# A change to a kernel

A Trainium2 kernel in raw Bass. Each change is traced through the code before it is run; then its result is given, and at the end why.

## The inputs

From the reference program:

~~~python
kernel_name = 'mk_seq_postln_d2_jaxref_r8_9fff14'
~~~

The reference program's inputs, by name, type and shape:

~~~text
L0_attn_q: float32 [2, 1024, 128]
L0_attn_Wq: float32 [128, 128]
L0_attn_Wk: float32 [128, 128]
L0_attn_Wv: float32 [128, 128]
L0_attn_Wo: float32 [128, 128]
L0_attn_gamma: float32 [16]
L0_ffn_gate_w: float32 [64, 128]
L0_ffn_gate_bias: float32 [64]
L0_ffn_Wg: float32 [64, 88, 128]
L0_ffn_Wu: float32 [64, 88, 128]
L0_ffn_Wd: float32 [64, 128, 88]
L0_ffn_Sg: float32 [176, 128]
L0_ffn_Su: float32 [176, 128]
L0_ffn_Sd: float32 [128, 176]
L1_attn_W_q: float32 [128, 128]
L1_attn_W_k: float32 [128, 128]
L1_attn_W_v: float32 [128, 128]
L1_attn_W_o: float32 [128, 128]
L1_attn_W_down_kv: float32 [128, 32]
L1_attn_W_up_k: float32 [32, 128]
L1_attn_W_up_v: float32 [32, 128]
L1_ffn_Wfc_s: float32 [128, 512]
L1_ffn_bfc_s: float32 [512]
L1_ffn_Wproj_s: float32 [512, 128]
L1_ffn_bproj_s: float32 [128]
L1_ffn_Wr: float32 [128, 8]
L1_ffn_Wfc: float32 [8, 128, 512]
L1_ffn_bfc: float32 [8, 512]
L1_ffn_Wproj: float32 [8, 512, 128]
L1_ffn_bproj: float32 [8, 128]
~~~

## The kernel

This version passes the check below. Parts that the changes do not touch are left out, as marked.

~~~python
from contextlib import ExitStack
import numpy as np
import concourse.bass as bass
from concourse import mybir
F32 = mybir.dt.float32
F32R = mybir.dt.float32r
BF16 = mybir.dt.bfloat16
ALU = mybir.AluOpType
ACT = mybir.ActivationFunctionType
AX = mybir.AxisListType
B, S, E = 2, 1024, 128
TOK = B * S
P = 128
H, HD = 16, 8
HQ = 4
NQUAD = H // HQ
NIT = B * NQUAD
HP = P // HQ
KB = S // P
GW = 512
NG = TOK // GW
NPART = 3
# ... lines 23 to 32 left out
DL = 32
# ... lines 34 to 36 left out
class Sems:
    def __init__(self, nc, ctx):
        self.nc, self.ctx = nc, ctx
    def __call__(self, name):
        return self.ctx.enter_context(self.nc.semaphore(name))
# ... lines 42 to 44 left out
def sbuf(nc, ctx):
    return lambda name, shape, dt: ctx.enter_context(nc.sbuf_tensor(name, shape, dt))
def psum(nc, ctx):
    return lambda name, width=GW: ctx.enter_context(nc.psum_tensor(name, [P, width], F32))
def split3(dve, nc, done, n, parts, rest, src, ready=None):
# ... lines 50 to 57 left out
def project_l0(nc, X, wq, wk, headsel, QS, KS, QN, KN):
    with ExitStack() as ctx:
        sb, pb, sem = sbuf(nc, ctx), psum(nc, ctx), Sems(nc, ctx)
# ... lines 61 to 72 left out
        with nc.Block() as block:
# ... lines 74 to 108 left out
            def _(act):
                def group(g):
# ... lines 111 to 116 left out
                    nc.scalar.activation(k2[:], psK[:], ACT.Copy, scale=-2.0).then_inc(sq_ready, 1)
# ... lines 118 to 134 left out
TILES0 = [[(7, 0, 1024)], [(6, 0, 896), (0, 896, 128)], [(5, 0, 768), (1, 768, 256)],
          [(4, 0, 640), (2, 640, 384)], [(3, 0, 512)]]
WIDTH0 = [sum(r[2] for r in t) for t in TILES0]
def pieces(a, b, cut=GW):
    while a < b:
        e = min(b, (a // cut + 1) * cut)
        yield a, e
# ... lines 142 to 148 stand in the diff
    with ExitStack() as ctx:
        sb, pb, sem = sbuf(nc, ctx), psum(nc, ctx), Sems(nc, ctx)
        QP = [sb(f"a0_QP{s}", [P, HQ, S], BF16) for s in range(2)]
        KP = [sb(f"a0_KP{s}", [P, HQ, S], BF16) for s in range(2)]
# ... lines 153 to 159 stand in the diff
        pack_loaded = [sem(f"pack_loaded{s}") for s in range(2)]
        slot_set = [sem(f"slot_set{s}") for s in range(2)]
        gamma_loaded, gamma_ready = sem("gamma_loaded"), sem("gamma_ready")
        ring_filled, ring_read, clamped, masked, pv_done, out_read = (
            sem(n) for n in ("ring_filled", "ring_read", "clamped", "masked", "pv_done", "out_read"))
        def set_slot(eng, nc_eng, s):
            for n, (rows, value) in enumerate(((QP[s][64:96], 0.0), (QP[s][96:P], BF16_ONES),
                                               (KP[s][64:96], BF16_ONES), (KP[s][96:P], 0.0))):
                if n:
                    eng.wait_ge(slot_set[s], n)
                nc_eng.memset(rows.bitcast(F32), value).then_inc(slot_set[s], 1)
            eng.wait_ge(slot_set[s], 4)
        with nc.Block() as block:
            @block.sync
            def _(sp):
                sp.dma_start(gam[:], gamma.partition_broadcast(P)).then_inc(gamma_loaded, 16)
                def load(b, q, s):
                    tok, heads = bass.ds(b * S, S), bass.ds(q * HQ, HQ)
                    got = pack_loaded[s]
                    for r in range(NPART):
                        rows = slice(r * 24, r * 24 + 24)
                        sp.dma_start(QP[s][rows], QS[heads, :, :, tok].rearrange("h i d t -> (i d) h t")).then_inc(got, 16)
                        sp.dma_start(KP[s][rows], KS[heads, r:r + 3, :, tok].rearrange("h i d t -> (i d) h t")).then_inc(got, 16)
                    sp.dma_start(QP[s][PAIRS:PAIRS + 3], QN[heads, :, tok].rearrange("h i t -> i h t")).then_inc(got, 16)
                    sp.dma_start(KP[s][ONES_ROW:ONES_ROW + 3], KN[heads, :, tok].rearrange("h i t -> i h t")).then_inc(got, 16)
                    sp.dma_start(XB[s][:], x_dram[:, tok]).then_inc(got, 16)
                    sp.dma_start(WV[s][:], wv[bass.ds(q, 1)].rearrange("a e n -> (a e) n")).then_inc(got, 16)
# ... lines 187 to 195 left out
            def _(pool):
                set_slot(pool, nc.gpsimd, 1)
                def mask(it, T, s):
                    for j in range(HQ):
# ... lines 200 to 206 stand in the diff
                with pool.Fori(0, NIT // 2) as k:
                    for s in range(2):
                        for T in range(NT):
                            mask(k * 2 + s, T, s)
            @block.tensor
            def _(pe):
                def values(it, k, s):
                    pe.wait_ge(pack_loaded[s], k * LOADS + LOADS)
                    if not isinstance(it, int) or it > 0:
                        pe.wait_ge(ring_read, it * STEPS - RING + 1)
                    for kb in range(KB):
                        last = nc.tensor.matmul(ring[0][:, kb * P:(kb + 1) * P], XB[s][:, kb * P:(kb + 1) * P],
                                                WV[s][:], start=True, stop=True)
                    last.then_inc(ring_filled, 1)
                def scores(it, T, j, s):
                    n = 1 + T * HQ + j
                    if not isinstance(it, int) or it > 0 or n >= RING:
                        pe.wait_ge(ring_read, it * STEPS + (n - RING + 1))
                    for kb, c0, w in TILES0[T]:
                        for a, b in pieces(c0, c0 + w):
# ... lines 227 to 264 stand in the diff
                    for s in range(2):
                        pair(k * 2 + s, k, s, False)
                pair(NIT - 2, NIT // 2 - 1, 0, False)
                pair(NIT - 1, NIT // 2 - 1, 1, True)
            @block.scalar
            def _(act):
                act.wait_ge(gamma_ready, 3)
                def pair(it, b_quad, s, first):
                    act.wait_ge(ring_filled, it * STEPS + 1)
                    if not first:
                        act.wait_ge(pv_done, it * NT - NT)
                    nc.scalar.activation(V[s][:], ring[0][:], ACT.Copy).then_inc(ring_read, 1)
                    for T in range(NT):
# ... lines 278 to 288 stand in the diff
                with act.Fori(1, NIT // 2) as k:
                    for s in range(2):
                        pair(k * 2 + s, (k % 2) * 2 + s, s, False)
            @block.vector
            def _(dve):
                set_slot(dve, nc.vector, 0)
                dve.wait_ge(gamma_loaded, 16)
                nc.vector.tensor_scalar(ng[:], gam[:], -1.0 / float(np.sqrt(HD)), None, ALU.mult).then_inc(gamma_ready, 1)
                nc.vector.tensor_scalar(lo[:], gam[:], 0.0, None, ALU.is_lt).then_inc(gamma_ready, 1)
                dve.wait_ge(gamma_ready, 2)
                nc.vector.tensor_scalar(hi[:], lo[:], 3.0e38, 1.0, ALU.mult, ALU.add).then_inc(gamma_ready, 1)
                dve.wait_ge(gamma_ready, 3)
# ... lines 301 to 307 stand in the diff
                    dve.wait_ge(pv_done, it * NT + NT)
                    o = OALL[:, bass.ds(it, 1), :] if not isinstance(it, int) else OALL[:, it, :]
                    nc.vector.tensor_copy(o, OUT[:]).then_inc(out_read, 1)
# ... lines 311 to 317 stand in the diff
                with dve.Fori(1, NIT // 2) as k:
                    for s in range(2):
                        pair(k * 2 + s, (k % 2) * 2 + s, s, False)
                copy_out(NIT - 1)
def add_and_norm(nc, name, X, Y, consts, terms=None, loads=()):
    mean_of = consts["mean_of"]
    with ExitStack() as ctx:
        sb, pb, sem = sbuf(nc, ctx), psum(nc, ctx), Sems(nc, ctx)
# ... lines 326 to 329 left out
        first, var = [pb(f"{name}_mean{g}") for g in range(NG)], [pb(f"{name}_var{g}") for g in range(NG)]
        loaded, delta, y_ready, mean, centred, squared, variance, dev, inv, done, eps_set = (
            sem(f"{name}_{n}") for n in ("loaded", "delta", "y_ready", "mean", "centred", "squared", "variance",
                                     "dev", "inv", "done", "eps_set"))
        def grp(t, g):
            return t[:, g * GW:(g + 1) * GW]
        with nc.Block() as block:
            if loads:
                @block.sync
                def _(sp):
                    for tile, src in loads:
                        sp.dma_start(tile, src).then_inc(loaded, 16)
            @block.tensor
            def _(pe):
                if terms:
                    pe.wait_ge(loaded, 16 * len(loads))
                    for g in range(NG):
                        pairs = terms(g)
                        for n, (a, b) in enumerate(pairs):
                            last = nc.tensor.matmul(first[g][:], a, b, start=(n == 0), stop=(n == len(pairs) - 1))
                        last.then_inc(delta, 1)
                for g in range(NG):
                    if terms:
                        pe.wait_ge(y_ready, g + 1)
                    nc.tensor.matmul(first[g][:], mean_of[:], grp(Y, g), start=True, stop=True).then_inc(mean, 1)
                for g in range(NG):
                    pe.wait_ge(squared, g + 1)
                    nc.tensor.matmul(var[g][:], mean_of[:], Q[g][:], start=True, stop=True).then_inc(variance, 1)
            @block.vector
            def _(dve):
                nc.vector.memset(eps[:], EPS).then_inc(eps_set, 1)
                if terms:
                    for g in range(NG):
                        dve.wait_ge(delta, g + 1)
                        nc.vector.tensor_tensor(grp(Y, g), grp(X, g), first[g][:], ALU.add).then_inc(y_ready, 1)
                    dve.wait_ge(y_ready, NG)
                for g in range(NG):
                    dve.wait_ge(mean, g + 1)
                    nc.vector.tensor_tensor(C[g][:], grp(Y, g), first[g][:], ALU.subtract).then_inc(centred, 1)
                for g in range(NG):
# ... lines 370 to 372 left out
                    nc.vector.tensor_tensor(grp(X, g), C[g][:], Q[g][:], ALU.mult).then_inc(done, 1)
# ... lines 374 to 384 left out
def route_l0(nc, X, gate_w, gate_bias, earlier, consts, GT):
    with ExitStack() as ctx:
        sb, pb, sem = sbuf(nc, ctx), psum(nc, ctx), Sems(nc, ctx)
        W = sb("r0_W", [P, NE0], F32)
# ... lines 389 to 402 left out
        with nc.Block() as block:
# ... lines 404 to 409 left out
            def _(pe):
                pe.wait_ge(loaded, 48)
                for t in range(NT_TOK):
                    last = nc.tensor.matmul(psL[:, t * NE0:(t + 1) * NE0], X[:, t * P:(t + 1) * P], W[:],
# ... lines 414 to 416 left out
                for t in range(NT_TOK):
                    last = nc.tensor.transpose(psT[t // 4][:, (t % 4) * P:(t % 4 + 1) * P],
# ... lines 419 to 476 left out
def experts_l0(nc, X, Y, GT, w_chunks, sel_chunks):
    with ExitStack() as ctx:
        sb, pb, sem = sbuf(nc, ctx), psum(nc, ctx), Sems(nc, ctx)
# ... lines 480 to 486 left out
        T = [sb(f"e0_T{s}", [P, GW], F32) for s in range(2)]
# ... lines 488 to 499 left out
        with nc.Block() as block:
# ... lines 501 to 524 left out
            def _(pe):
# ... lines 526 to 529 left out
                def down(n, s, g, start=False):
                    pe.wait_ge(h_ready, n + 1)
                    nc.tensor.matmul(acc[g][:], RAW[s][:, 2, :], HT[g % 2][:], start=start, stop=True,
                                     skip_group_check=True).then_inc(down_done, 1)
# ... lines 534 to 599 left out
def project_l1(nc, X, weights, decays, QS, KS, LATD):
    with ExitStack() as ctx:
        sb, pb, sem = sbuf(nc, ctx), psum(nc, ctx), Sems(nc, ctx)
        W = {n: sb(f"p1_{n}", list(w.shape), F32) for n, w in weights.items()}
# ... lines 604 to 607 left out
        part = [[sb(f"p1_part{m}{i}", [P, GW], BF16) for i in range(NPART)] for m in range(2)]
# ... lines 609 to 615 left out
        with nc.Block() as block:
# ... lines 617 to 654 left out
            def _(act):
                def group(g):
# ... lines 657 to 663 left out
                    for w in range(NV + 1):
                        if w < NV:
# ... lines 666 to 670 left out
                            nc.scalar.activation(part[w % 2][0][:], val[w % 2][:], ACT.Copy).then_inc(act_part, 1)
                        if w:
                            wait(act, rest_done, g * NV + w)
                            nc.scalar.activation(part[(w - 1) % 2][1][:], rest[(w - 1) % 2][:], ACT.Copy).then_inc(act_part, 1)
# ... lines 675 to 680 left out
            def _(dve):
                dve.wait_ge(loaded, 16 * (len(weights) + 1))
                def group(g):
                    pos = bass.ds((g % 2) * GW, GW)
                    for w in range(NV + 1):
# ... lines 686 to 696 left out
                        if w:
# ... lines 698 to 704 left out
                            nc.vector.tensor_tensor(rest[v % 2][:], val[v % 2][:], part[v % 2][0][:], ALU.subtract).then_inc(rest_done, 1)
# ... lines 706 to 709 left out
            def _(pool):
                def group(g):
                    for w in range(NV):
                        wait(pool, act_part, g * 8 + P2[w])
                        nc.gpsimd.tensor_tensor(part[w % 2][2][:], rest[w % 2][:], part[w % 2][1][:], ALU.subtract).then_inc(last_part, 1)
                group(0)
                with pool.Fori(1, NG) as g:
                    group(g)
# ... lines 718 to 727 stand in the diff
        KP = [sb(f"a1_KP{s}", [P, 2, HQ, S], BF16) for s in range(SLOTS1)]
        LAT = [sb(f"a1_LAT{s}", [DL, S], F32) for s in range(SLOTS1)]
        WV = [sb(f"a1_WV{s}", [DL, P], F32) for s in range(SLOTS1)]
# ... lines 731 to 745 stand in the diff
        (cor_loaded, s_filled, s_read, m_filled, m_read, masked, pv_done, out_read, out_stored, neg_done, m_rows,
         v_set) = (sem(n) for n in ("cor_loaded", "s_filled", "s_read", "m_filled", "m_read", "masked", "pv_done",
                                    "out_read", "out_stored", "neg_done", "m_rows", "v_set"))
        def known(it):
            return isinstance(it, int)
        def score_cols(T):
            for a, b in pieces(0, T * P):
                yield a, b, T - 1, 0
            for a, b in pieces(T * P, S):
                yield a, b, T, 1
        def set_slot(eng, nc_eng, s):
            for n, (rows, value) in enumerate(((QP[s][64:96], 0.0), (QP[s][96:P], 0.0), (KP[s][64:96], BF16_ONES),
                                               (KP[s][96:P], 0.0))):
                if n:
                    eng.wait_ge(slot_set[s], n)
                nc_eng.memset(rows.bitcast(F32), value).then_inc(slot_set[s], 1)
            eng.wait_ge(slot_set[s], 4)
        with nc.Block() as block:
            @block.sync
            def _(sp):
                def load(b, q, s):
                    tok, heads = bass.ds(b * S, S), bass.ds(q * HQ, HQ)
                    got = pack_loaded[s]
                    for a in range(2):
                        for r in range(NPART):
                            rows = slice(r * 24, r * 24 + 24)
                            sp.dma_start(QP[s][rows, a], QS[a, heads, :, :, tok].rearrange("h i d t -> (i d) h t")).then_inc(got, 16)
                            sp.dma_start(KP[s][rows, a], KS[a, heads, r:r + 3, :, tok].rearrange("h i d t -> (i d) h t")).then_inc(got, 16)
                    sp.dma_start(LAT[s][:], LATD[:, tok]).then_inc(got, 16)
                    sp.dma_start(WV[s][:], upv[bass.ds(q, 1)].rearrange("a e n -> (a e) n")).then_inc(got, 16)
                def max_rows(it, s):
                    sp.wait_ge(m_read, it * MS + NM + 2)
                    for i in range(2):
                        for a in range(2):
                            sp.dma_start(QP[s][PAIRS + i:PAIRS + i + 1, a], MT[:, i, :]).then_inc(m_rows, 16)
# ... lines 781 to 783 left out
                sp.dma_start(COR[:], correct).then_inc(cor_loaded, 16)
                sp.dma_start(ID[:], ident16).then_inc(cor_loaded, 16)
                for s in range(SLOTS1):
# ... lines 787 to 790 left out
                def refill(it, b, q, s):
                    sp.wait_ge(s_read, it * NS + NS)
                    load(b, q, s)
                refill(0, 0, 3, 0)
                for it in range(1, NIT):
                    store(it - 1)
                    if it + 1 < NIT:
                        max_rows(it + 1, (it + 1) % SLOTS1)
                    if it + 3 < NIT:
                        refill(it, (it + 3) // NQUAD, (it + 3) % NQUAD, it % SLOTS1)
                store(NIT - 1)
                sp.wait_ge(out_stored, NIT * 16)
            @block.gpsimd
            def _(pool):
                set_slot(pool, nc.gpsimd, 1)
# ... lines 806 to 812 stand in the diff
                                last = nc.gpsimd.affine_select(out=d, in_=d, compare_op=ALU.is_ge, fill=0.0, base=0,
                                                               pattern=[[-1, P]], channel_multiplier=1)
                            if T < KB:
                                d = PR[T % 3][:, j, T * P:(T + 1) * P]
                                last = nc.gpsimd.affine_select(out=d, in_=d, compare_op=ALU.is_gt, fill=0.0, base=0,
                                                               pattern=[[1, P]], channel_multiplier=-1)
                            last.then_inc(masked, 1)
# ... lines 820 to 827 stand in the diff
                    t0 = half * GW
# ... lines 829 to 912 stand in the diff
                    for r in range(SLOTS1):
                        nxt = (r + 2) % SLOTS1
                        pe.wait_ge(pack_loaded[nxt], k * LOADS + LOADS * (1 + (r + 2) // SLOTS1))
                        pair(k * 3 + (r + 1), (r + 1) % SLOTS1, False)
                pair(NIT - 1, (NIT - 1) % SLOTS1, True)
            @block.scalar
# ... lines 919 to 946 stand in the diff
                    nc.vector.tensor_reduce(neg[:], hm, AX.X, ALU.max).then_inc(neg_done, 1)
                    dve.wait_ge(neg_done, it * 4 + 1)
                    nc.vector.tensor_scalar(neg[:], neg[:], -1.0, None, ALU.mult).then_inc(neg_done, 1)
                    dve.wait_ge(neg_done, it * 4 + 2)
                    nc.vector.tensor_copy(neg_part[:, 0, :], neg[:]).then_inc(neg_done, 1)
                    dve.wait_ge(neg_done, it * 4 + 3)
                    nc.vector.tensor_tensor(neg_part[:, 1, :], neg[:], neg_part[:, 0, :], ALU.subtract).then_inc(neg_done, 1)
                    if not known(it) or it > 0:
                        dve.wait_ge(m_rows, it * 64)
# ... lines 956 to 969 stand in the diff
                    if not known(it) or it > 0:
                        dve.wait_ge(out_stored, it * 16)
# ... lines 972 to 981 stand in the diff
                for s in range(SLOTS1):
                    nc.vector.memset(V[s][:], 0.0).then_inc(v_set, 1)
                dve.wait_ge(v_set, SLOTS1)
                for s in range(SLOTS1):
                    ones = V[s][:].rearrange("p (n c) -> p n c", c=HP)[:, :, HD:HD + 1]
                    nc.vector.memset(ones, 1.0).then_inc(v_set, 1)
                dve.wait_ge(v_set, 2 * SLOTS1)
# ... lines 989 to 995 stand in the diff
                    for r in range(SLOTS1):
                        pair(k * 3 + (r + 1), (r + 1) % SLOTS1, False, False)
                pair(NIT - 1, (NIT - 1) % SLOTS1, False, True)
                copy_out(NIT - 1)
def normalise(nc, OD, OALL, den_pick, consts):
    with ExitStack() as ctx:
        sb, pb, sem = sbuf(nc, ctx), psum(nc, ctx), Sems(nc, ctx)
        pick = sb("n_pick", [P, HQ], F32)
        rec = sb("n_rec", [P, NIT * KB, HQ], F32)
        psD = pb("n_psD")
        psB = [pb(f"n_psB{r}") for r in range(4)]
        loaded, pick_loaded, dens, inverse, spread, scaled = (
            sem(f"n_{n}") for n in ("loaded", "pick_loaded", "dens", "inverse", "spread", "scaled"))
        with nc.Block() as block:
# ... lines 1010 to 1015 left out
            def _(pe):
                pe.wait_ge(pick_loaded, 16)
                pe.wait_ge(loaded, 16 * NIT)
                for it in range(NIT):
                    for kb in range(KB):
                        n = it * KB + kb
                        last = nc.tensor.matmul(psD[:, n * HQ:(n + 1) * HQ], OALL[:, it, kb * P:(kb + 1) * P], pick[:],
                                                start=True, stop=True)
                last.then_inc(dens, 1)
                pe.wait_ge(inverse, 1)
                for u in range(2 * NIT):
                    if u >= 4:
                        pe.wait_ge(scaled, u - 3)
                    for n in range(4):
                        for j in range(HQ):
                            col = rec[:, u * 4 + n, j:j + 1].to_broadcast([P, HP])
                            last = nc.tensor.matmul(psB[u % 4][j * HP:(j + 1) * HP, n * P:(n + 1) * P], col,
                                                    consts["ident"][:], start=True, stop=True)
                    last.then_inc(spread, 1)
            @block.vector
            def _(dve):
                dve.wait_ge(dens, 1)
                nc.vector.reciprocal(rec[:].rearrange("p n j -> p (n j)"), psD[:, 0:NIT * KB * HQ]).then_inc(inverse, 1)
# ... lines 1039 to 1044 left out
def route_l1(nc, X, wr, earlier, consts, GT):
    with ExitStack() as ctx:
        sb, pb, sem = sbuf(nc, ctx), psum(nc, ctx), Sems(nc, ctx)
        W = sb("r1_W", [P, NE1], F32)
# ... lines 1049 to 1057 left out
        with nc.Block() as block:
# ... lines 1059 to 1063 left out
            def _(pe):
                pe.wait_ge(loaded, 32)
                for t in range(NT_TOK):
                    last = nc.tensor.matmul(psL[:, t * NE1:(t + 1) * NE1], X[:, t * P:(t + 1) * P], W[:], start=True, stop=True)
                last.then_inc(logits, 1)
                pe.wait_ge(copied, 2)
                for t in range(NT_TOK):
                    last = nc.tensor.transpose(psT[t // 4][0:2 * G1, (t % 4) * P:(t % 4 + 1) * P],
# ... lines 1072 to 1117 left out
def experts_l1(nc, X, Y, GT, w_experts, sel_experts, bias_fc, bias_proj):
    NX = NE1 + 1
    SE = NG * CH1
    with ExitStack() as ctx:
        sb, pb, sem = sbuf(nc, ctx), psum(nc, ctx), Sems(nc, ctx)
# ... lines 1123 to 1140 left out
        with nc.Block() as block:
# ... lines 1142 to 1171 left out
            def _(pe):
                def down(n, s, i):
                    g, c = i // CH1, i % CH1
                    pe.wait_ge(h_ready, n + 1)
                    nc.tensor.matmul(acc[g][:], RAW[s][:, 1, c * P:(c + 1) * P], HT[i % 2][:], start=False, stop=True,
                                     skip_group_check=True).then_inc(down_done, 1)
# ... lines 1178 to 1244 left out
def build(nc, a, out):
    q0 = nc.dram_tensor("q0_parts", (H, NPART, HD, TOK), BF16).ap()
# ... lines 1247 to 1249 left out
    q1 = nc.dram_tensor("q1_parts", (2, H, NPART, HD, TOK), BF16).ap()
# ... lines 1251 to 1253 left out
    with ExitStack() as ctx:
        sb = sbuf(nc, ctx)
        X = sb("X", [P, TOK], F32)
# ... lines 1257 to 1265 left out
        def output_terms(quads, OALL):
            def terms(g):
                b, half = g // 2, g % 2
# ... lines 1269 to 1271 left out
        with ExitStack() as part:
            OALL = sbuf(nc, part)("OALL0", [P, NIT, S], F32)
# ... lines 1274 to 1283 left out
        with ExitStack() as part:
            OALL = sbuf(nc, part)("OALL1", [P, NIT, S], F32)
# ... lines 1286 to 1316 left out
    rows = np.arange(CH0 * P)
    sel0[CHS + rows // P, :, rows // I0, rows % P] = 1
    first = np.concatenate([w["L1_ffn_Wfc"], w["L1_ffn_Wfc_s"][None]])
    second = np.concatenate([w["L1_ffn_Wproj"], w["L1_ffn_Wproj_s"][None]])
    second = second.reshape(NE1 + 1, CH1, P, P).transpose(0, 2, 1, 3).reshape(NE1 + 1, P, HID)
# ... lines 1322 to 1328 left out
    scale = E ** -0.5
    decays = np.stack([scale * np.exp(pos), scale * np.exp(-pos), np.exp(-pos), np.exp(pos)])
    correct = np.ones((P, 896))
    row, col = np.arange(P)[:, None], np.arange(P)[None, :]
# ... lines 1333 to 1360 left out
~~~

## The check

Each version is built for the chip and then run in the instruction-level simulator with its race detector on. The run must end, and the outputs must be finite and agree with the reference within bounds. A version can fail by a data race, a semaphore race, a deadlock, NaN or inf, wrong values, a read of memory that it has not written, or a refusal by the build. The simulator fills memory that was never written with NaN and refuses most reads of bytes that still belong to an earlier tile.

## Change 1, to the kernel above

~~~diff
--- before.py
+++ after.py
@@ -142,7 +142,7 @@
         a = e
 def attention_l0(nc, x_dram, wv, gamma, QS, KS, QN, KN, OALL):
     NT = len(TILES0)
-    RING = 3
+    RING, LAG = 3, 2
     STEPS = 1 + NT * HQ
     LOADS = (3 + 3 + 2 + 2) * 16
     assert STEPS % RING == 0
@@ -153,7 +153,7 @@
         XB = [sb(f"a0_XB{s}", [P, S], F32) for s in range(2)]
         WV = [sb(f"a0_WV{s}", [P, P], F32) for s in range(2)]
         V = [sb(f"a0_V{s}", [P, S], F32) for s in range(2)]
-        PR = [sb(f"a0_PR{s}", [P, HQ, S], F32) for s in range(2)]
+        PR = [sb(f"a0_PR{T}", [P, HQ, S], F32) for T in range(NT)]
         gam, ng, lo, hi = (sb(f"a0_{n}", [P, H], F32) for n in ("gam", "ng", "lo", "hi"))
         ring = [pb(f"a0_ring{r}", S) for r in range(RING)]
         OUT = pb("a0_OUT", S)
@@ -200,7 +200,7 @@
                         pool.wait_ge(clamped, it * (NT * HQ) + (T * HQ + j + 1))
                         pool.nop(nofuse=True)
                         for kb, c0, n in TILES0[T]:
-                            d = PR[(s * NT + T) % 2][:, j, c0 + n - P:c0 + n]
+                            d = PR[T][:, j, c0 + n - P:c0 + n]
                             last = nc.gpsimd.affine_select(out=d, in_=d, compare_op=ALU.is_gt, fill=0.0, base=0,
                                                            pattern=[[-1, P]], channel_multiplier=1)
                         last.then_inc(masked, 1)
@@ -227,38 +227,41 @@
                             last = nc.tensor.matmul(ring[n % RING][:, a:b], KP[s][:, j, kb * P:(kb + 1) * P],
                                                     QP[s][:, j, a - c0:b - c0], start=True, stop=True)
                     last.then_inc(ring_filled, 1)
-                def weigh(it, T, s, half):
-                    if half == 0:
+                def weigh(it, T, s, quarter):
+                    if quarter == 0:
                         pe.wait_ge(masked, it * (NT * HQ) + (T + 1) * HQ)
                         if T == 0 and (not isinstance(it, int) or it > 0):
                             pe.wait_ge(out_read, it)
-                    parts = [(kb, c0, a, b) for kb, c0, w in TILES0[T] for a, b in pieces(0, w)]
-                    cut = (len(parts) + 1) // 2
-                    parts = parts[:cut] if half == 0 else parts[cut:]
-                    last = None
-                    for kb, c0, a, b in parts:
-                        for j in range(HQ):
-                            rows = slice(j * HP, (j + 1) * HP)
-                            last = nc.tensor.matmul(OUT[rows, a:b], V[s][:, kb * P + j * HP:kb * P + (j + 1) * HP],
-                                                    PR[(s * NT + T) % 2][:, j, c0 + a:c0 + b],
-                                                    start=(T == 0), stop=(T == NT - 1), skip_group_check=True)
-                    return last
+                    done = 0
+                    for kb, c0, w in TILES0[T]:
+                        for a, b in pieces(0, w, GW // 2):
+                            at, done = done, done + b - a
+                            if at // (GW // 2) != quarter:
+                                continue
+                            for j in range(HQ):
+                                rows = slice(j * HP, (j + 1) * HP)
+                                last = nc.tensor.matmul(OUT[rows, a:b], V[s][:, kb * P + j * HP:kb * P + (j + 1) * HP],
+                                                        PR[T][:, j, c0 + a:c0 + b], start=(T == 0 and a % GW == 0),
+                                                        stop=(T == NT - 1), skip_group_check=True)
+                    if quarter == (WIDTH0[T] - 1) // (GW // 2):
+                        last.then_inc(pv_done, 1)
                 def pair(it, k, s, last_pair):
-                    for T in range(1, NT + 1):
-                        ahead = T < NT or not last_pair
-                        if T == NT and ahead:
+                    for T in range(NT):
+                        ahead = T + LAG < NT or not last_pair
+                        if T + LAG == NT and ahead:
                             values(it + 1, k + s, 1 - s)
                         for j in range(HQ):
-                            if ahead:
-                                scores(it if T < NT else it + 1, T % NT, j, s if T < NT else 1 - s)
-                            if j == 2:
-                                first = weigh(it, T - 1, s, 0)
-                            if j == 3:
-                                second = weigh(it, T - 1, s, 1)
-                        (second or first).then_inc(pv_done, 1)
+                            if T + LAG < NT:
+                                scores(it, T + LAG, j, s)
+                            elif ahead:
+                                scores(it + 1, T + LAG - NT, j, 1 - s)
+                            for quarter in {0: (), 1: (), 2: (0, 1), 3: (2, 3)}[j] if T == 0 else (j,):
+                                if quarter <= (WIDTH0[T] - 1) // (GW // 2):
+                                    weigh(it, T, s, quarter)
                 values(0, 0, 0)
-                for j in range(HQ):
-                    scores(0, 0, j, 0)
+                for T in range(LAG):
+                    for j in range(HQ):
+                        scores(0, T, j, 0)
                 pair(0, 0, 0, False)
                 pair(1, 0, 1, False)
                 with pe.Fori(1, NIT // 2 - 1) as k:
@@ -278,11 +281,11 @@
                         for j in range(HQ):
                             n = 1 + T * HQ + j
                             act.wait_ge(ring_filled, it * STEPS + (n + 1))
-                            if j == 0 and not (first and T < 2):
-                                act.wait_ge(pv_done, it * NT + (T - 1))
+                            if j == 0 and not first:
+                                act.wait_ge(pv_done, it * NT + (T + 1 - NT))
                             act.nop(nofuse=True)
                             head = bass.ds(b_quad * HQ + j, 1)
-                            nc.scalar.activation(PR[(s * NT + T) % 2][:, j, 0:WIDTH0[T]], ring[n % RING][:, 0:WIDTH0[T]],
+                            nc.scalar.activation(PR[T][:, j, 0:WIDTH0[T]], ring[n % RING][:, 0:WIDTH0[T]],
                                                  ACT.Exp, scale=ng[:, head]).then_inc(ring_read, 1)
                 pair(0, 0, 0, True)
                 pair(1, 1, 1, False)
@@ -301,7 +304,7 @@
                 def clamp(it, T, s, b_quad):
                     for j in range(HQ):
                         dve.wait_ge(ring_read, it * STEPS + (2 + T * HQ + j))
-                        p = PR[(s * NT + T) % 2][:, j, 0:WIDTH0[T]]
+                        p = PR[T][:, j, 0:WIDTH0[T]]
                         head = bass.ds(b_quad * HQ + j, 1)
                         nc.vector.tensor_scalar(p, p, lo[:, head], hi[:, head], ALU.max, ALU.min).then_inc(clamped, 1)
                 def copy_out(it):
@@ -311,7 +314,7 @@
                 def pair(it, b_quad, s, first):
                     for T in range(NT):
                         clamp(it, T, s, b_quad)
-                        if T == 0 and not first:
+                        if T == 1 and not first:
                             copy_out(it - 1)
                 pair(0, 0, 0, True)
                 pair(1, 1, 1, False)
@@ -718,10 +721,12 @@
 SLOTS1 = 3
 def attention_l1(nc, upv, correct, ident16, QS, KS, LATD, OD):
     NT = KB + 1
-    NS = NT * HQ
+    LAG = 2
+    NS = NT * HQ * 2
     NM = KB * HQ * 2
     MS = NM + 4
     LOADS = (6 + 6 + 2) * 16
+    assert NS % 3 == 0 and SLOTS1 * MS % 3 == 0
     with ExitStack() as ctx:
         sb, pb, sem = sbuf(nc, ctx), psum(nc, ctx), Sems(nc, ctx)
         QP = [sb(f"a1_QP{s}", [P, 2, HQ, S], BF16) for s in range(SLOTS1)]
@@ -731,15 +736,15 @@
         V = [sb(f"a1_V{s}", [P, S], F32) for s in range(SLOTS1)]
         PR = [sb(f"a1_PR{r}", [P, HQ, S], F32) for r in range(3)]
         COR = sb("a1_COR", [P, 896], F32)
-        junk = sb("a1_junk", [P, GW], F32)
+        junk = sb("a1_junk", [P, 2, GW], BF16)
         OST = sb("a1_OST", [P, S], F32)
         half_max = sb("a1_half_max", [P, HQ, KB, 2], F32)
         neg = sb("a1_neg", [P, HQ * KB], F32)
         neg_part = sb("a1_neg_part", [P, 2, HQ * KB], BF16)
         ID = sb("a1_ID", [P, P], BF16)
         MT = sb("a1_MT", [HQ * KB, 2, P], BF16)
-        ring = [pb(f"a1_ring{r}", S) for r in range(2)]
-        mring = [pb(f"a1_mring{r}") for r in range(2)]
+        ring = [pb(f"a1_ring{r}") for r in range(3)]
+        mring = [pb(f"a1_mring{r}") for r in range(3)]
         OUT = pb("a1_OUT", S)
         slot_set = [sem(f"slot_set{s}") for s in range(SLOTS1)]
         pack_loaded = [sem(f"pack_loaded{s}") for s in range(SLOTS1)]
@@ -806,7 +811,7 @@
                 with pool.Fori(0, NIT) as it:
                     for T in range(NT):
                         for j in range(HQ):
-                            pool.wait_ge(s_read, it * NS + (T * HQ + j + 1))
+                            pool.wait_ge(s_read, it * NS + (T * HQ + j + 1) * 2)
                             pool.nop(nofuse=True)
                             if T:
                                 d = PR[T % 3][:, j, (T - 1) * P:T * P]
@@ -820,8 +825,8 @@
             @block.tensor
             def _(pe):
                 def ring_free(it, i):
-                    if not known(it) or it * MS + i >= 2:
-                        pe.wait_ge(m_read, it * MS + (i - 1))
+                    if not known(it) or it * MS + i >= 3:
+                        pe.wait_ge(m_read, it * MS + (i - 2))
                 def max_scores(it, i, s):
                     sb_, j, half = i // (2 * HQ), (i // 2) % HQ, i % 2
                     ring_free(it, i)
@@ -829,84 +834,92 @@
                     split = min(max((sb_ + 1) * P, t0), t0 + GW)
                     for a, b, var in ((t0, split, 1), (split, t0 + GW, 0)):
                         if a < b:
-                            last = nc.tensor.matmul(mring[i % 2][:, a - t0:b - t0],
+                            last = nc.tensor.matmul(mring[(s * MS + i) % 3][:, a - t0:b - t0],
                                                     QP[s][0:PAIRS, var, j, sb_ * P:(sb_ + 1) * P],
                                                     KP[s][0:PAIRS, var, j, a:b], start=True, stop=True)
                     last.then_inc(m_filled, 1)
-                def turn_max(it, i):
+                def turn_max(it, i, s):
                     part = i - NM
                     if part == 0:
                         pe.wait_ge(neg_done, it * 4 + 4)
                     ring_free(it, i)
-                    nc.tensor.transpose(mring[i % 2][0:HQ * KB, 0:P // 2].bitcast(BF16), neg_part[:, part, :], ID[:]).then_inc(m_filled, 1)
+                    nc.tensor.transpose(mring[(s * MS + i) % 3][0:HQ * KB, 0:P // 2].bitcast(BF16), neg_part[:, part, :], ID[:]).then_inc(m_filled, 1)
                 def values(it, i, s):
                     ring_free(it, i)
                     half = i - NM - 2
                     for n in range(4):
                         kb = half * 4 + n
-                        last = nc.tensor.matmul(mring[i % 2][:, n * P:(n + 1) * P], LAT[s][:, kb * P:(kb + 1) * P], WV[s][:],
+                        last = nc.tensor.matmul(mring[(s * MS + i) % 3][:, n * P:(n + 1) * P], LAT[s][:, kb * P:(kb + 1) * P], WV[s][:],
                                                 start=True, stop=True)
                     last.then_inc(m_filled, 1)
-                def scores(it, T, j, s):
-                    n = T * HQ + j
+                def scores(it, T, j, half, s):
+                    n = (T * HQ + j) * 2 + half
                     if n == 0:
                         pe.wait_ge(m_rows, it * 64 + 64)
-                    if not known(it) or it * NS + n >= 2:
-                        pe.wait_ge(s_read, it * NS + (n - 1))
+                    if not known(it) or it * NS + n >= 3:
+                        pe.wait_ge(s_read, it * NS + (n - 2))
                     for a, b, kb, var in score_cols(T):
-                        last = nc.tensor.matmul(ring[n % 2][:, a:b], KP[s][:, var, j, kb * P:(kb + 1) * P],
-                                                QP[s][:, var, j, a:b], start=True, stop=True)
+                        if a // GW == half:
+                            last = nc.tensor.matmul(ring[n % 3][:, a - half * GW:b - half * GW],
+                                                    KP[s][:, var, j, kb * P:(kb + 1) * P], QP[s][:, var, j, a:b],
+                                                    start=True, stop=True)
                     last.then_inc(s_filled, 1)
-                def weigh(it, T, s, half):
-                    if half == 0:
-                        pe.wait_ge(masked, it * NS + (T + 1) * HQ)
+                def weigh(it, T, s, quarter):
+                    if quarter == 0:
+                        pe.wait_ge(masked, it * (NT * HQ) + (T + 1) * HQ)
                         if T == 0:
                             pe.wait_ge(m_read, it * MS + MS)
                             if not known(it) or it > 0:
                                 pe.wait_ge(out_read, it)
+                    q0, q1 = quarter * (GW // 2), (quarter + 1) * (GW // 2)
                     for a, b, kb, var in score_cols(T):
-                        if a // GW != half:
-                            continue
-                        for j in range(HQ):
-                            last = nc.tensor.matmul(OUT[j * HP:(j + 1) * HP, a:b], V[s][:, kb * P + j * HP:kb * P + (j + 1) * HP],
-                                                    PR[T % 3][:, j, a:b], start=(T == 0), stop=(T == NT - 1),
-                                                    skip_group_check=True)
-                    if half == 1:
+                        a, b = max(a, q0), min(b, q1)
+                        if a < b:
+                            for j in range(HQ):
+                                last = nc.tensor.matmul(OUT[j * HP:(j + 1) * HP, a:b],
+                                                        V[s][:, kb * P + j * HP:kb * P + (j + 1) * HP],
+                                                        PR[T % 3][:, j, a:b], start=(T == 0 and a % GW == 0),
+                                                        stop=(T == NT - 1), skip_group_check=True)
+                    if quarter == 3:
                         last.then_inc(pv_done, 1)
                 def pair(it, s, last_pair):
                     s1 = (s + 1) % SLOTS1
                     issued = 0
-                    for T in range(1, NT + 1):
+                    maxima = (NT - LAG - 1) * HQ * 2
+                    for T in range(NT):
                         for j in range(HQ):
-                            if T < NT:
-                                scores(it, T, j, s)
-                            elif not last_pair:
-                                scores(it + 1, 0, j, s1)
-                            if not last_pair:
-                                want = min(NM, -(-NM * ((T - 1) * HQ + j + 1) // (7 * HQ)))
+                            for half in range(2):
+                                if T + LAG < NT:
+                                    scores(it, T + LAG, j, half, s)
+                                elif not last_pair:
+                                    scores(it + 1, T + LAG - NT, j, half, s1)
+                                if last_pair:
+                                    continue
+                                want = min(NM, -(-NM * ((T * HQ + j) * 2 + half + 1) // maxima))
                                 while issued < want:
                                     max_scores(it + 1, issued, s1)
                                     issued += 1
-                                if T == NT - 1 and j >= 1:
-                                    if j == 1:
-                                        turn_max(it + 1, NM)
-                                        turn_max(it + 1, NM + 1)
-                                    else:
-                                        values(it + 1, NM + j, s1)
-                            if j >= 2:
-                                weigh(it, T - 1, s, j - 2)
+                            if T == NT - LAG - 1 and not last_pair:
+                                if j < 2:
+                                    turn_max(it + 1, NM + j, s1)
+                                else:
+                                    values(it + 1, NM + j, s1)
+                            for quarter in {0: (), 1: (), 2: (0, 1), 3: (2, 3)}[j] if T == 0 else (j,):
+                                weigh(it, T, s, quarter)
                 def packs(it_count, s):
                     pe.wait_ge(pack_loaded[s], it_count)
                 pe.wait_ge(cor_loaded, 32)
                 packs(LOADS, 0)
                 for i in range(NM):
                     max_scores(0, i, 0)
-                turn_max(0, NM)
-                turn_max(0, NM + 1)
+                turn_max(0, NM, 0)
+                turn_max(0, NM + 1, 0)
                 values(0, NM + 2, 0)
                 values(0, NM + 3, 0)
-                for j in range(HQ):
-                    scores(0, 0, j, 0)
+                for T in range(LAG):
+                    for j in range(HQ):
+                        for half in range(2):
+                            scores(0, T, j, half, 0)
                 packs(LOADS, 1)
                 pair(0, 0, False)
                 with pe.Fori(0, 2) as k:
@@ -919,28 +932,29 @@
             def _(act):
                 def pair(it):
                     for T in range(NT):
-                        for j in range(HQ):
-                            n = T * HQ + j
+                        for i in range(2 * HQ):
+                            n, half = T * HQ * 2 + i, i % 2
                             act.wait_ge(s_filled, it * NS + (n + 1))
-                            if j == 0 and not (known(it) and T < 3):
+                            if i == 0 and not (known(it) and T < 3):
                                 act.wait_ge(pv_done, it * NT + (T - 2))
-                            nc.scalar.activation(PR[T % 3][:, j, :], ring[n % 2][:], ACT.Exp).then_inc(s_read, 1)
+                            nc.scalar.activation(PR[T % 3][:, i // 2, half * GW:(half + 1) * GW], ring[n % 3][:],
+                                                 ACT.Exp).then_inc(s_read, 1)
                 pair(0)
                 with act.Fori(1, NIT) as it:
                     pair(it)
             @block.vector
             def _(dve):
-                def take_max(it, i):
+                def take_max(it, i, s):
                     sb_, j, half = i // (2 * HQ), (i // 2) % HQ, i % 2
                     dve.wait_ge(m_filled, it * MS + (i + 1))
                     out = half_max[:, j, sb_, half:half + 1]
                     if sb_ // 4 == half:
                         c = 384 - (sb_ % 4) * P
                         dve.nop(nofuse=True)
-                        nc.vector.tensor_tensor_reduce(out=junk[:], in0=mring[i % 2][:], in1=COR[:, c:c + GW], scale=1.0,
+                        nc.vector.tensor_tensor_reduce(out=junk[:, j % 2, :], in0=mring[(s * MS + i) % 3][:], in1=COR[:, c:c + GW], scale=1.0,
                                                        scalar=-3.0e38, op0=ALU.mult, op1=ALU.max, accum_out=out).then_inc(m_read, 1)
                     else:
-                        nc.vector.tensor_reduce(out, mring[i % 2][:], AX.X, ALU.max).then_inc(m_read, 1)
+                        nc.vector.tensor_reduce(out, mring[(s * MS + i) % 3][:], AX.X, ALU.max).then_inc(m_read, 1)
                 def finish_max(it, s):
                     dve.wait_ge(m_read, it * MS + NM)
                     hm = half_max[:].rearrange("p j b a -> p (j b) a")
@@ -956,14 +970,14 @@
                     for part in range(2):
                         i = NM + part
                         dve.wait_ge(m_filled, it * MS + (i + 1))
-                        nc.vector.tensor_copy(MT[:, part, :], mring[i % 2][0:HQ * KB, 0:P // 2].bitcast(BF16)).then_inc(m_read, 1)
+                        nc.vector.tensor_copy(MT[:, part, :], mring[(s * MS + i) % 3][0:HQ * KB, 0:P // 2].bitcast(BF16)).then_inc(m_read, 1)
                     if not known(it) or it > 2:
                         dve.wait_ge(pv_done, (it - 2) * NT)
                     for half in range(2):
                         i = NM + 2 + half
                         dve.wait_ge(m_filled, it * MS + (i + 1))
                         heads = V[s][:].rearrange("p (n c) -> p n c", c=HP)[:, half * 16:half * 16 + 16, 0:HD]
-                        src = mring[i % 2][:].rearrange("p (n c) -> p n c", c=HP)[:, :, 0:HD]
+                        src = mring[(s * MS + i) % 3][:].rearrange("p (n c) -> p n c", c=HP)[:, :, 0:HD]
                         nc.vector.tensor_copy(heads, src).then_inc(m_read, 1)
                 def copy_out(it):
                     dve.wait_ge(pv_done, it * NT + NT)
@@ -972,10 +986,10 @@
                     nc.vector.tensor_copy(OST[:], OUT[:]).then_inc(out_read, 1)
                 def pair(it, s, first, last_pair):
                     for i in range(NM):
-                        if i == 4 and not first:
+                        if i == 2 and not first:
                             copy_out(it - 1)
                         if not last_pair:
-                            take_max(it + 1, i)
+                            take_max(it + 1, i, (s + 1) % SLOTS1)
                     if not last_pair:
                         finish_max(it + 1, (s + 1) % SLOTS1)
                 set_slot(dve, nc.vector, 0)
@@ -989,7 +1003,7 @@
                 set_slot(dve, nc.vector, 2)
                 dve.wait_ge(cor_loaded, 32)
                 for i in range(NM):
-                    take_max(0, i)
+                    take_max(0, i, 0)
                 finish_max(0, 0)
                 pair(0, 0, True, False)
                 with dve.Fori(0, 2) as k:
~~~

### Trace

1. The hunks, in order.
   - l0 constants: `LAG = 2`.
   - l0 `PR`: one tile per `T` (5 instead of 2), with the pool, ACT and DVE indices following.
   - l0 `weigh`: quarters of 256 columns, start flag `T == 0 and a % GW == 0`; `pair` on PE runs scores two tiles ahead.
   - l0 ACT: `pv_done` wait now `it * NT + (T + 1 - NT)`. DVE: `copy_out` moves to `T == 1`.
   - l1 constants: `NS` doubles to 72. `junk` becomes two BF16 halves. `ring` and `mring` become three one-bank tiles each.
   - l1 pool, PE, ACT and DVE: waits and indices follow; weighing in quarters; `copy_out` at `i == 2`.

2. Space. In l0, `QP` and `KP` take 16 KiB each, `XB` 8, `WV` 1, `V` 8 and `PR` 5 × 16 = 80. With `OALL0` 32 and `X` 8 that is 169 KiB plus small and unprinted tiles. In l1, `QP`, `KP` and `PR` take 48 each, and `LAT`, `WV`, `V`, `COR`, `junk`, `OST` another 35; with `X` that is 187 KiB, and `junk` keeps its 2 KiB. The grown phase stays below the phase that already fits beside the same outer tiles. PSUM: l0 has 3 × 2 + 2 = 8 banks; l1 has 3 + 3 + 2 = 8. Both fit exactly.

3. Do the l0 quarters cover each tile once? T=0 has pieces at 0, 256, 512, 768, quarters 0 to 3. T=1: 0, 256, 512, 768 (128 wide), then block 0 at 896, quarter 3. T=2: three pieces, then `at` = 768, quarter 3. T=3: 0, 256, 512 (128 wide), then 640 (quarter 2) and 896 (quarter 3). T=4: quarters 0 and 1. `(WIDTH0[T] - 1) // 256` is 3 and, for T=4, 1, so `pv_done` rises once per tile, on the last matmul. Coverage is complete.

4. Does the new start flag corrupt accumulation? For T=0, quarter 0 (`a` = 0) starts on each 32-row quadrant and clears the whole bank's bits there. Quarter 1 (`a` = 256) does not start. The Trainium skill, PSUM page, says a matmul without the first flag overwrites where the bit is clear, so 256:512 is overwritten. Quarters 2 and 3 repeat this in bank 1. Starting at 256 too would have cleared bits, but every quarter of T=0 precedes T=1 in any case. l1 gives `a` = 0, 256, 512, 768 for T=0, the same pattern. Values hold.

5. l0 ring order. The prologue issues values(0), then scores T=0 and 1. `pair` issues T=2, 3, 4 at steps 0 to 2, then values(it+1) and the next T=0 at step 3, and T=1 at step 4. Fill indices run 0 to 20, as ACT reads them. `STEPS` is 21, so `n % 3` is continuous; values waits for it·21−2, which covers index 18 of the previous trip.

6. l0 `PR` reuse. Tile T of trip it overwrites tile T of it−1, which needs (it−1)·5+T+1 = it·5+T−4, exactly the ACT wait. For it=1, T=0 that is 1; T=4 is 5. Could it deadlock? The next T=0 is scored at step 3, after weigh 0; T=4 of the next trip is scored after all five weighs. No cycle. The `pv_done` wait carries the clamp and mask, because PE waited on `masked` first.

7. l0 `OUT`. `copy_out(it - 1)` waits for `pv_done` it·5 and follows clamp T=1, whose scores were issued in the previous pair. `weigh(it, 0)` waits for `out_read` it at j=2, after scores of T=2 that need only ACT. DVE depends on nothing later, so the bank is read before it is rewritten. `V[s]` keeps its wait of it·5−5, covering trip it−2. The SP refill wait in lines 187 to 195 is left out; values(it+1) needs a slot whose previous user, it−1, finished before `pair(it)`.

8. l1 scores. For T=5, `score_cols` gives 0:512, 512:640, 640:1024, so each half has a matmul, inside one bank. `n` runs 0 to 71, 72 % 3 = 0. The wait n−2 frees index n−3. Pool waits (T·4+j+1)·2, both halves of head j. `masked` rises 36 per trip, and the wait is now `it * (NT * HQ)`. SP's refill uses `NS`, hence all 72 reads. These counts agree.

9. `mring`. `MS` = 68, not a multiple of 3, so the slot must depend on the trip: `(s * MS + i) % 3` with s = it % 3 equals (it·68+i) % 3. Trip 0 starts at 0, trip 1 at 2, trip 2 at 1, trip 3 at 0. PE passes `s1`, DVE `(s + 1) % SLOTS1`, the same number. The wait i−2 frees the buffer three back.

10. Max pacing: `maxima` = 48, so 64 are issued by T=5, j=3, half 1. T=6 then gives turns 64, 65 at j=0, 1 and values 66, 67 at j=2, 3. In T=0, index 5 waits for read 3, which DVE makes after `copy_out` at i=2; that wants `pv_done` it·9, already reached by PE. Turn 64 needs `neg_done`, which needs only the 64 reads and earlier `m_rows`. Scores(it+1) at T=7 wait for `m_rows`, which SP sends after the store gated on `out_read` it. No cycle closes.

11. Does the deeper `mring` lose an implied DVE order on `junk`? `m_filled` for i now proves reads through i−3 only. Diagonal maxima for consecutive heads are 2 apart, so one buffer would be unordered. `junk[:, j % 2, :]` is reused 4 apart, which is covered. At sb_ 3 to 4 the half changes and the distance grows to 5; across trips, far more. Closed by the alternation.

12. Is BF16 `junk` legal? It is an elementwise SBUF output; the maximum goes to FP32 `half_max` through `accum_out`. A rounded maximum would only shift the exponent offset, which normalisation cancels. The build's own check of this operand is not printed.

13. l1 `PR` and `V`. ACT waits it·9+T−2, three tiles back. Exp T+2 needs weigh T−1, issued before step T. `V` of trip it waits (it−2)·9, covering trip it−3.

14. Forecast: no fault found. The riskiest access is the `junk` rewrite under the three-deep `mring`, closed by `junk[:, j % 2, :]`; next is the unstarted quarter of `OUT`, closed by the whole-bank clear. A pass is expected.

Verdict before the run: it passes the check (chance of passing: 88 in 100).

### Result

The version passed the check.

## Why change 1 passed

A near version failed with a data race:

~~~text
RaceCondition: Single-core race (core 0)
WRITE(a1_junk) without proper synchronization with prior op WRITE(a1_junk) which is DVE instruction #755, but this WRITE is only synchronized with DVE instructions through #754.
Prior Instruction I-8392 : DVE TENSOR_TENSOR_REDUCE_MULT_MAX out=[dt.float32@a1_junk_set:[[512, 128], [1, 512]], dt.float32@a1_half_max_set:[[64, 128], [1, 1]]] in=[dt.float32@a1_mring0_set:[[512, 128], [1, 512]], dt.float32@a1_COR_set+384:[[896, 128], [1, 512]], -300000000000000000000000000000000000000, 1] isa_opcode=174 verify=True op_name=TENSOR_TENSOR_REDUCE_MULT_MAX rd1_en=True subdim=0 shape=CustomDveShape.TTSS imm2=0.0 row=1 perf_max=0 stateful=False 
[cut]
~~~

From that version to this one:

~~~diff
--- before.py
+++ after.py
@@ -256,6 +256,7 @@
                             elif ahead:
                                 scores(it + 1, T + LAG - NT, j, 1 - s)
-                            if j <= (WIDTH0[T] - 1) // (GW // 2):
-                                weigh(it, T, s, j)
+                            for quarter in {0: (), 1: (), 2: (0, 1), 3: (2, 3)}[j] if T == 0 else (j,):
+                                if quarter <= (WIDTH0[T] - 1) // (GW // 2):
+                                    weigh(it, T, s, quarter)
                 values(0, 0, 0)
                 for T in range(LAG):
@@ -736,5 +737,5 @@
         PR = [sb(f"a1_PR{r}", [P, HQ, S], F32) for r in range(3)]
         COR = sb("a1_COR", [P, 896], F32)
-        junk = sb("a1_junk", [P, GW], F32)
+        junk = sb("a1_junk", [P, 2, GW], BF16)
         OST = sb("a1_OST", [P, S], F32)
         half_max = sb("a1_half_max", [P, HQ, KB, 2], F32)
@@ -904,5 +905,6 @@
                                 else:
                                     values(it + 1, NM + j, s1)
-                            weigh(it, T, s, j)
+                            for quarter in {0: (), 1: (), 2: (0, 1), 3: (2, 3)}[j] if T == 0 else (j,):
+                                weigh(it, T, s, quarter)
                 def packs(it_count, s):
                     pe.wait_ge(pack_loaded[s], it_count)
@@ -950,5 +952,5 @@
                         c = 384 - (sb_ % 4) * P
                         dve.nop(nofuse=True)
-                        nc.vector.tensor_tensor_reduce(out=junk[:], in0=mring[(s * MS + i) % 3][:], in1=COR[:, c:c + GW], scale=1.0,
+                        nc.vector.tensor_tensor_reduce(out=junk[:, j % 2, :], in0=mring[(s * MS + i) % 3][:], in1=COR[:, c:c + GW], scale=1.0,
                                                        scalar=-3.0e38, op0=ALU.mult, op1=ALU.max, accum_out=out).then_inc(m_read, 1)
                     else:
@@ -985,5 +987,5 @@
                 def pair(it, s, first, last_pair):
                     for i in range(NM):
-                        if i == 16 and not first:
+                        if i == 2 and not first:
                             copy_out(it - 1)
                         if not last_pair:
~~~

The easiest place to break was the scratch output of the diagonal maxima. Rule: two writes of the same bytes on DVE need a semaphore chain or an explicit drain between them; by the message, queue order alone does not count.

The old kernel had two `mring` tiles. PE waited for `m_read` of `it * MS + (i - 1)` before filling index i, so DVE's `m_filled` wait proved the reads through i−2, exactly the preceding diagonal maximum. With three tiles the wait is `i - 2` and proves only i−3. Indices 0 and 2 then share one `junk` with nothing between; in trip 0 index 2 has no ring wait at all (`>= 3`).

The near version failed there. The prior write in its message has `half_max` offset 0, `mring0` and `COR+384`, which is index 0 of a trip with s = 0. The second write is not named; it is likely index 2.

Here `junk[:, j % 2, :]` puts the same half four indices apart. Index 4 follows a wait for `m_read` 2, so index 0 is done. BF16 keeps the buffer at 2 KiB. `junk` is not read in the printed lines, so what the race would do on a chip is not run.

The trace in hindsight. The forecast was right. Step 11 decided it: it found the lost implied order and the line that restores it.

Step 4 is false at "but every quarter of T=0 precedes T=1 in any case": a start at column 256 would clear the bits of 0:256, and T=1 would then overwrite the T=0 sum there. The flag `a % GW == 0` is needed; the step's main finding holds.

Step 11's "across trips, far more" is false: the distance is 7 (61 to 68, 63 to 70). The wait `dve.wait_ge(m_read, it * MS + NM)` covers it.

Step 10's store gate and step 7's refill wait rested on left-out lines. The pass settles these, the BF16 `junk` operand of step 12 and the space of step 2 for this check.

To carry over. When a ring between two engines gets deeper, recount which earlier consumer instructions the fill wait still proves finished, and check every scratch output that relied on the old count.
